# A change to a kernel

A Trainium2 kernel in raw Bass. Each change is traced through the code before it is run; then its result is given, and at the end why.

## The inputs

From the reference program:

~~~python
kernel_name = 'mk_xattn_ffn_d2_seqx_r4_8ab025'
~~~

The reference program's inputs, by name, type and shape:

~~~text
x: float32 [32, 112, 256]
ctx_1024: float32 [32, 375, 256]
L0_xattn_Wq: float32 [256, 1024]
L0_xattn_Wk: float32 [256, 1024]
L0_xattn_Wv: float32 [256, 1024]
L0_xattn_Wo: float32 [1024, 256]
L0_xattn_bo: float32 [256]
L0_ffn_w1: float32 [1024, 256]
L0_ffn_conv_w: float32 [1024, 1, 3]
L0_ffn_conv_b: float32 [1024]
L0_ffn_w2: float32 [256, 1024]
L1_xattn_Wq: float32 [256, 256]
L1_xattn_Wk: float32 [256, 256]
L1_xattn_Wv: float32 [256, 256]
L1_xattn_Wo: float32 [256, 256]
L1_xattn_q_norm_w: float32 [16]
L1_xattn_k_norm_w: float32 [16]
L1_ffn_w1: float32 [1024, 256]
L1_ffn_b1: float32 [1024]
L1_ffn_w2: float32 [256, 1024]
L1_ffn_b2: float32 [256]
~~~

## The kernel

This version passes the check below. Parts that the changes do not touch are left out, as marked.

~~~python
from contextlib import ExitStack
import numpy as np
import concourse.bass as bass
from concourse import mybir
F32 = mybir.dt.float32
F32R = mybir.dt.float32r
BF16 = mybir.dt.bfloat16
ALU = mybir.AluOpType
ACT = mybir.ActivationFunctionType
AX_X = mybir.AxisListType.X
P = 128
ROUND = 12582912.0
WHOLE = 8388608.0
LN_EPS = 1e-5
# ... lines 15 to 21 stand in the diff
        self.sem, self.per = sem, per
        self.base = self.n = 0
        self.round = None
    def begin(self, b):
# ... lines 26 to 30 left out
    def link(self, eng, ins):
        self.n += 1
        ins.then_inc(self.sem, 1)
        done = self.n if self.round is None else self.round * self.per + (self.base + self.n)
        eng.wait_ge(self.sem, done)
def xattn_ffn_kernel(nc, A, x3_dram, out):
    B, T, D = A["x"].shape
    S = A["ctx"].shape[2]
    INNER = A["wq0"].shape[1]
    F = A["f0w1T"].shape[1]
    H = 16
    DH0 = INNER // H
    DH1 = D // H
    DC = D // P
    IC = INNER // P
    FC = F // P
    KT = 3
    SK = S // KT
    SE = S + S % 2
    HT = 4
    assert SK * KT == S and SK <= P and IC == 8 and FC == 8 and DC == 2 and HT * T <= 512
    CH = 4
# ... lines 53 to 55 left out
    assert B * D <= IC * SE + KT * INNER + 3 * KT * D and NCH * DC * CW <= 4 * DC * INNER
    G = H
    PAIRS = H // 2
    HEADS1 = [8 * c + n for c in range(DC) for n in (0, 4, 2, 6, 1, 5, 3, 7)]
    with ExitStack() as ctx:
        def sb(name, shape, dt=F32):
            return ctx.enter_context(nc.sbuf_tensor(name, shape, dt))
        def sem(name):
            return ctx.enter_context(nc.semaphore(name))
        ps = ctx.enter_context(nc.psum_tensor("ps", [P, 4, 512], F32))
        pt = ctx.enter_context(nc.psum_tensor("pt", [P, 2, 512], F32))
        pa = ctx.enter_context(nc.psum_tensor("pa", [P, 2, 512], F32))
        pt_b0, pt_b1 = (pt[:, n, :].bitcast(BF16) for n in range(2))
        pa_b0 = pa[:, 0, :].bitcast(BF16)
        ident = sb("ident", [P, P])
        identb = sb("identb", [P, P], BF16)
        ones = sb("ones", [P, P])
        mask1 = sb("mask1", [P, 4])
        nhalf = sb("nhalf", [P, KT * H])
# ... lines 75 to 115 left out
        prob_first = sb("prob", [T, 4, S])
        prob_rings = [prob_first[:, :, :], f1w_room[0:T, 0:4 * S].rearrange("p (h s) -> p h s", h=4)]
        def prob(p, n):
            return prob_rings[p % 4 // 2][:, 2 * (p % 2) + n, :]
        probT = sb("probT", [SK, 8, KT, T])
# ... lines 121 to 127 left out
        xr = sb("xr", [T, D])
# ... lines 129 to 140 left out
        krs = sb("krs", [SK, 3, KT * H])
        qsq = hr[:, 0:D]
        q1b = sb("q1b", [T, D])
        qrs = sb("qrs", [T, 3, H])
        kT1 = sb("kT1", [P, DC, S])
        v1 = sb("v1", [SK, KT, H // 2, 4, DH1])
        q1 = q0_room[:, IC * T:IC * T + DC * 4 * T].rearrange("p (c m t) -> p c m t", c=DC, m=4)
        nmx = sb("nmx", [T, 2 * H])
        rsum = sb("rsum", [T, 2 * H])
        rinv = sb("rinv", [T, 2 * H])
# ... lines 151 to 160 left out
        outc = flat(probT)[0:T, 0:CH * D].rearrange("p (c d) -> p c d", c=CH)
# ... lines 162 to 168 left out
        hidden_a = [ps[:, 0:2, 0:CW], ps[:, 2:4, 0:CW], pt[:, 0:2, 0:CW]]
# ... lines 170 to 173 left out
        names = (
            "const_in wk0_in wv0_in wkv1_in f0w1_in f0w2_in late_in w_hi w_lo ident_ready zeros_ready "
            "wsum_ready wsum_done w_quant f1w1_in f1w2_in "
            "x_in ctx_in cT_hi cT_lo k0_ready k0_sb v0_ready v0_sb var0 rstd0 xn0_ready xT0_ready xT0_sb "
# ... lines 178 to 184 stand in the diff
        ).split()
# ... lines 186 to 191 stand in the diff
        OPENING, MIDDLE, CLOSING = range(3)
        def pair_of(i, part):
            if part == OPENING:
                return 0, i
            if part == CLOSING:
                return 1, i
# ... lines 198 to 203 stand in the diff
        def _(sp):
            def load_w(dst, src, name):
                sp.dma_start(dst, src).then_inc(s[name], 16)
            def load_ctx(k):
# ... lines 208 to 210 left out
            load_w(ident[:], A["ident"], "ident_ready")
# ... lines 212 to 215 left out
            small = [(mask1, "mask1"), (bo, "bo"), (ropq, "ropq"), (ropk, "ropk"), (nwq, "nwq"),
# ... lines 217 to 253 left out
            sp.wait_ge(s["pv"], at(0, CLOSING, B - 1))
# ... lines 255 to 269 left out
        def _(pe):
# ... lines 271 to 292 left out
            def v0_terms(i, first=0, end=len(TERMS)):
                t, half = i // 2, i % 2
                return exact3(v0_bank(i), lambda l, c: cT[l][:, c, t * SK:(t + 1) * SK],
                              lambda r, c: wv0[r][:, c, half * 512:(half + 1) * 512], first, end)
            def x0_transpose(k):
                pe.wait_ge(s["k0_sb"], k * IC + IC)
                pe.wait_ge(s["xn0_ready"], k + 1)
                for c in range(DC):
                    last = pe.transpose(ps[:, 0, c * T:(c + 1) * T], xn0[:, c * P:(c + 1) * P], ident[0:T, 0:T])
                last.then_inc(s["xT0_ready"], 1)
            def q0_proj(k, g, heads=range(HT)):
                pe.wait_ge(s["v0_sb"], k * 6 + (g + 1))
                pe.wait_ge(s["xT0_sb"], k + 1)
                for j in heads:
# ... lines 307 to 309 left out
                if HT - 1 in heads:
                    last.then_inc(s["q0_ready"], 1)
            def scores(i, part, b):
                layer, p = pair_of(i, part)
                if part != OPENING or i >= 2:
                    pe.wait_ge(s["exped"], at(i - 1, part, b))
                for n in range(2):
                    if layer == 0:
                        r = DH0 * n
                        q, k = q0[r:r + DH0, p, :], kT0[r:r + DH0, p, 0:S]
                    else:
                        h = HEADS1[2 * p + n]
                        r = 64 * (h % 8 // 4)
                        q, k = q1[r:r + 64, h // 8, h % 4, :], kT1[r:r + 64, h // 8, :]
# ... lines 324 to 329 stand in the diff
                        pe.wait_ge(s["pT_odd" if n else "pT_even"], at(i, part, b))
                    for t in range(KT):
                        last = pe.transpose(pt[0:SK, n, t * T:(t + 1) * T],
                                            prob(i, n)[:, t * SK:(t + 1) * SK], ident[0:T, 0:T])
                    last.then_inc(s["pT"], 1)
            def values0(i, part, b):
                p = pair_of(i, part)[1]
                pe.wait_ge(s["pT_even"], at(i + 1, part, b))
                pe.wait_ge(s["pT_odd"], at(i + 1, part, b))
                for t in range(KT):
                    for n in range(2):
                        r = DH0 * n
                        h = 2 * p + n
                        last = pe.matmul(pa[r:r + DH0, p // HT, (p % HT) * T:(p % HT + 1) * T],
                                         v0[0:SK, t, h * DH0:(h + 1) * DH0], probT[:, 2 * (i % 4) + n, t, :],
                                         start=(t == 0), stop=(t == KT - 1))
                last.then_inc(s["pv"], 1)
            def values1(i, part, b):
                p = pair_of(i, part)[1]
                pe.wait_ge(s["pT_even"], at(i + 2, part, b))
                pe.wait_ge(s["pT_odd"], at(i + 2, part, b))
                for t in range(KT):
                    for n in range(4):
                        pair, odd = HEADS1[2 * p + n] // 2, HEADS1[2 * p + n] % 2
                        r = 32 * (pair % 4)
                        vals = v1[:, t, pair, 2 * odd:2 * odd + 2, :].rearrange("p a e -> p (a e)")
                        last = pe.matmul(pa[r:r + 32, 1, (pair // 4) * T:(pair // 4 + 1) * T], vals,
                                         probT[:, (2 * (i % 4) + n) % 8, t, :],
                                         start=(odd == 0 and t == 0), stop=(odd == 1 and t == KT - 1))
                last.then_inc(s["pv"], 2)
            def kv1_proj(b, t):
                exact3(ps[0:SK, t, :], lambda l, c: cT[l][:, c, t * SK:(t + 1) * SK],
# ... lines 362 to 366 left out
                last.then_inc(s["wo1_ready"], 1)
            def wo0_product(b, half):
                pe.wait_ge(s["o_sb"], b * 3 + (half + 1))
                for j in range(HT * half, HT * half + HT):
# ... lines 371 to 397 stand in the diff
                        pe.wait_ge(s["o_sb"], b * 3 + 3)
                    if i >= 3 and i % 2 == 1 and pair_of(i - 3, part)[0] == 0:
                        values0(i - 3, part, b)
                        values0(i - 2, part, b)
                    if i >= 3 and pair_of(i - 3, part) in ((1, 0), (1, 2), (1, 4), (1, 6)):
                        values1(i - 3, part, b)
                    if part != CLOSING and i >= count - 2:
                        k = 0 if part == OPENING else b + 1
                        if i == count - 2:
                            pe.wait_ge(s["exped"], at(count - 1, part, b))
                        kv1_proj(k, i - (count - 2))
                if part != CLOSING:
                    pe.wait_ge(s["exped"], at(count, part, b))
                    kv1_proj(k, 2)
                if part == MIDDLE:
                    wo1_product(b)
                turn(count - 1, part, b)
                if part == CLOSING:
                    values1(PAIRS - 2, part, b)
                    wo1_product(b)
                else:
                    values0(count - 2, part, b)
                    wo0_product(k, 0)
            def rest(b, last_batch):
                values0(G - 1, MIDDLE, b - 1)
                if not last_batch:
                    pe.wait_ge(s["kv1_sb"], b * KT + KT)
# ... lines 425 to 429 left out
                if not last_batch:
# ... lines 431 to 435 left out
                for c in range(DC):
                    last = pe.transpose(pt_b0[:, c * T:(c + 1) * T], xq[:, c * P:(c + 1) * P], identb[0:T, 0:T])
                last.then_inc(s["xqT_ready"], 1)
                pe.wait_ge(s["diag_ready"], b + 1)
                pe.matmul(pa[:, 1, 0:T], ones[0:T, :], diag[:], start=True, stop=True).then_inc(s["rb_ready"], 1)
                if not last_batch:
# ... lines 442 to 454 left out
                for j in range(FC):
                    if j % HT == 0:
                        pe.wait_ge(s["y_ready"], b * 2 + (j // HT + 1))
                    last = pe.transpose(pa[0:T, j // HT, (j % HT) * P:(j % HT + 1) * P], th[:, j, :], ident[:])
                    if j % HT == HT - 1:
                        last.then_inc(s["yT_ready"], 1)
                if not last_batch:
# ... lines 462 to 465 left out
                for j in range(FC):
                    if j % HT == 0:
                        pe.wait_ge(s["hq_ready"], b * 2 + (j // HT + 1))
                    last = pe.transpose((pt_b0, pt_b1)[j // HT][:, (j % HT) * T:(j % HT + 1) * T],
                                        hq[:, j * P:(j + 1) * P], identb[0:T, 0:T])
# ... lines 471 to 473 left out
                for c in range(DC):
                    for t in range(KT):
                        last = pe.transpose(pa[:, c, t * SK:(t + 1) * SK], k1b[:, t, c * P:(c + 1) * P],
                                            ident[0:SK, 0:SK])
                    last.then_inc(s["k1T_ready"], 1)
                for j in range(FC):
                    if j % HT == 0:
                        pe.wait_ge(s["hqT_sb"], b * 2 + (j // HT + 1))
                    last = pe.matmul(pt[0:T, 0, 0:D], hqT[:, j, :], f0w2[:, j, :], start=(j == 0), stop=(j == FC - 1))
                last.then_inc(s["ffn_ready"], 1)
                if not last_batch:
                    pe.wait_ge(s["q0_sb"], b * 2 + 3)
                    scores(0, MIDDLE, b)
                    v0_proj(b + 1, [3])
                pe.wait_ge(s["xn2_ready"], b + 1)
                for c in range(DC):
                    last = pe.transpose(pt[:, 0, c * T:(c + 1) * T], xn[:, c * P:(c + 1) * P], ident[0:T, 0:T])
                last.then_inc(s["xn2T_ready"], 1)
                if not last_batch:
                    q0_proj(b + 1, 1, range(1, HT))
                pe.wait_ge(s["k1T_sb"], b * DC + DC)
                pe.wait_ge(s["xn2T_sb"], b + 1)
                for c in range(DC):
                    last = pe.matmul(pa[0:T, 0, 0:D], xn2T[:, c, :], wq1[:, c, :], start=(c == 0), stop=(c == DC - 1))
                last.then_inc(s["q1_ready"], 1)
                if not last_batch:
                    v0_terms(4, 0, 2)
                    pe.wait_ge(s["v0_sb"], b * 6 + 10)
                    pe.wait_ge(s["q0_sb"], b * 2 + 4)
# ... lines 503 to 509 stand in the diff
                        scores(i, CLOSING, b)
            def weight_sum(n):
                pe.wait_ge(s["wsum_ready"], n + 1)
                pe.matmul(pt[:, 0, n:n + 1], ones[:], wmean[:, n:n + 1], start=True, stop=True)\
# ... lines 514 to 536 left out
            for i in range(AHEAD):
                scores(i, OPENING, 0)
            attention(OPENING, 0)
            pe.wait_ge(s["w_quant"], 2)
            with pe.Fori(0, B - 1) as b:
                rest(b, False)
                attention(MIDDLE, b)
            rest(B - 1, True)
            attention(CLOSING, B - 1)
            for n in range(2):
# ... lines 547 to 549 left out
                for c in range(DC):
                    src = wnat[n].rearrange("p (f d) -> p f d", f=FC if n == 0 else DC)
                    for j in range(FC):
                        piece = src[:, j, c * P:(c + 1) * P] if n == 0 else src[:, c, j * P:(j + 1) * P]
                        last = pe.transpose(ps[:, 2 * n + c, :].bitcast(BF16)[:, j * P:(j + 1) * P], piece, identb[:])
                    last.then_inc(s["wT_ready"], 1)
            pe.wait_ge(s["g_used"], 1)
            pe.transpose(pt[0:1, 0, 0:T], t8[0:T, 0, 0:1], ident[0:T, 0:T]).then_inc(s["g_ready"], 1)
            pe.wait_ge(s["g_used"], 2)
            pe.matmul(pt[:, 1, 0:1], ones[0:1, :], t8[0:1, 1, 0:1], start=True, stop=True).then_inc(s["g_ready"], 1)
# ... lines 560 to 585 left out
            pe.transpose(pt[0:1, 0, 0:P], t8[:, 2, 0:1], ident[:]).then_inc(s["g_ready"], 1)
            pe.wait_ge(s["g_used"], 4)
            pe.matmul(pt[:, 1, 0:1], ones[0:1, :], t8[0:1, 3, 0:1], start=True, stop=True).then_inc(s["g_ready"], 1)
# ... lines 589 to 593 left out
            def second(c, n):
# ... lines 595 to 598 left out
                dst = (pt if n < 2 else pa)[0:T, n % 2, 0:D]
# ... lines 600 to 608 left out
            for n in range(2):
                last = pe.matmul(pa[0:T, n, 0:D], ones[:, 0:T], dg2[:, n, :], start=True, stop=True)
# ... lines 611 to 620 left out
        def _(act):
            def copy(dst, src):
                return act.activation(dst, src, ACT.Copy)
            def ctx_hi(k):
                act.wait_ge(s["ctx_in"], k * 16 + 16)
                copy(cT[0][:, :, 0:S], craw[:]).then_inc(s["cT_hi"], 1)
            def k0_copy(k, pieces):
                for j in pieces:
                    act.wait_ge(s["k0_ready"], k * IC + (j + 1))
                    copy(kT0[:, j, 0:S], ps[:, (j + 1) % 4, 0:S]).then_inc(s["k0_sb"], 1)
            def x0_copy(k):
                act.wait_ge(s["xT0_ready"], k + 1)
                copy(xn0T[:], ps[:, 0, 0:DC * T].rearrange("p (c t) -> p c t", c=DC)).then_inc(s["xT0_sb"], 1)
            def v0_copy(k, pieces):
                for i in pieces:
                    act.wait_ge(s["v0_ready"], k * 6 + (i + 1))
# ... lines 637 to 658 stand in the diff
                copy(k1[:, t, :], ps[0:SK, t, 0:D])
                act.activation(k1a[:, t, :], ps[0:SK, t, 0:D], ACT.Square)
                copy(v1[:, t, :, 0:4:3, :], ps[0:SK, t, D:2 * D].rearrange("p (j o e) -> p j o e", o=2, e=DH1))\
                    .then_inc(s["kv1_sb"], 1)
            def attention(part, b):
                count = G if part == MIDDLE else PAIRS
                k = 0 if part == OPENING else b + 1
                for i in range(count):
                    if part == MIDDLE and i == LEAD + PAIRS + 2:
                        o1_copy(part, b)
                    if part != CLOSING and i == count - 2:
                        act.wait_ge(s["pv"], at(count - HT, part, b))
                        copy(oT[:, 0:HT, :], pa[:, 0, 0:HT * T].rearrange("p (j t) -> p j t", j=HT))\
                            .then_inc(s["o_sb"], 1)
                    if i >= 1:
                        turned(i - 1, part, b)
                    if i + AHEAD < count:
# ... lines 676 to 682 stand in the diff
                turned(count - 1, part, b)
                if part != CLOSING:
                    kv1_copy(k, 2)
# ... lines 686 to 694 stand in the diff
                copy(oT1[:], pa[:, 1, 0:DC * T].rearrange("p (j t) -> p j t", j=DC)).then_inc(s["o_sb"], 1)
            def rest(b, last_batch):
                if not last_batch:
                    ctx_hi(b + 1)
                act.wait_ge(s["pv"], at(G, MIDDLE, b - 1))
                copy(oT[:, HT:IC, :], pa[:, 1, 0:HT * T].rearrange("p (j t) -> p j t", j=HT)).then_inc(s["o_sb"], 1)
                if not last_batch:
                    k0_copy(b + 1, range(0, 4))
                act.wait_ge(s["xqT_ready"], b + 1)
                copy(xqT[:], pt_b0[:, 0:DC * T].rearrange("p (c t) -> p c t", c=DC)).then_inc(s["xqT_sb"], 1)
                act.wait_ge(s["rb_ready"], b + 1)
                copy(rb[:], pa[:, 1, 0:T]).then_inc(s["rb_sb"], 1)
                if not last_batch:
                    k0_copy(b + 1, [4])
                for j in range(FC):
                    if j % HT == 0:
                        act.wait_ge(s["h_sb"], b * 2 + (j // HT + 1))
                    act.activation(z[:, j, :], hp[:, j, 0:T], ACT.Identity, bias=convb[:, j:j + 1],
                                   scale=convw[:, j, 0:1]).then_inc(s["conv0"], 1)
                if not last_batch:
                    k0_copy(b + 1, [5, 6])
                for n in range(2):
                    act.wait_ge(s["conv_ready"], b * 2 + (n + 1))
                    act.activation(th[:, HT * n:HT * n + HT, :], z[:, HT * n:HT * n + HT, :], ACT.Tanh, scale=0.5)\
                        .then_inc(s["tanh_ready"], 1)
                    if n == 0 and not last_batch:
                        k0_copy(b + 1, [7])
                if not last_batch:
# ... lines 723 to 725 left out
                act.activation(hr[:, F // 2:F], pa[0:T, 1, :], ACT.Copy, scale=am[:, 4:5]).then_inc(s["hr_ready"], 1)
                if not last_batch:
                    v0_copy(b + 1, [2])
                for n, bank in enumerate((pt_b0, pt_b1)):
                    act.wait_ge(s["hqT_ready"], b * 2 + (n + 1))
                    copy(hqT[:, HT * n:HT * n + HT, :], bank[:, 0:HT * T].rearrange("p (c t) -> p c t", c=HT))\
                        .then_inc(s["hqT_sb"], 1)
                for c in range(DC):
                    act.wait_ge(s["k1T_ready"], b * DC + (c + 1))
                    copy(kT1[:, c, :], pa[:, c, 0:S]).then_inc(s["k1T_sb"], 1)
                if not last_batch:
                    v0_copy(b + 1, [3])
                act.wait_ge(s["xn2T_ready"], b + 1)
# ... lines 739 to 746 stand in the diff
                    v0_copy(b + 1, [4])
                else:
                    query_copies(b)
                    for i in range(AHEAD):
                        exps(i, CLOSING, b)
            for n, (dst, src, arrived) in enumerate(((wk0, stage[0][:], "wk0_in"), (wv0, stage[1][:], "wv0_in"))):
                act.wait_ge(s[arrived], 16)
                copy(flat(dst[0], F32R), src).then_inc(s["w_hi"], 1)
# ... lines 755 to 760 left out
            copy(flat(wkv1[0], F32R), stage[0][:, 0:DC * 2 * D]).then_inc(s["w_hi"], 1)
# ... lines 762 to 765 left out
            for i in range(AHEAD):
                exps(i, OPENING, 0)
            attention(OPENING, 0)
            with act.Fori(0, B - 1) as b:
                rest(b, False)
                attention(MIDDLE, b)
            rest(B - 1, True)
            attention(CLOSING, B - 1)
            for n, w in enumerate((f1w1, f1w2)):
                for c in range(DC):
                    act.wait_ge(s["wT_ready"], 2 * n + c + 1)
                    src = ps[:, 2 * n + c, :].bitcast(BF16)
                    if n == 0:
                        copy(w[:, c, :], src).then_inc(s["wT_sb"], 1)
                    else:
                        copy(w[:, :, c * P:(c + 1) * P], src.rearrange("p (f d) -> p f d", f=FC))\
                            .then_inc(s["wT_sb"], 1)
            def centre(c):
                for n in range(CH):
                    row = x3_all[:, bass.ds(c * CH + n, 1), :].rearrange("p a d -> p (a d)")
                    act.activation(x3n[:, n, :], row, ACT.Relu,
                                   bias=row_scale[:, 1, bass.ds(c * CH + n, 1)],
                                   scale=row_scale[:, 0, bass.ds(c * CH + n, 1)]).then_inc(s["xn3_ready"], 1)
            def xqT3_copy(c):
                act.wait_ge(s["xq3T_ready"], c + 1)
                copy(xqT3[:, bass.ds(c, 1), :, :].rearrange("p a d n -> p (a d) n"),
# ... lines 792 to 805 left out
            def relu(c, i):
# ... lines 807 to 810 left out
                for f in range(2):
                    n = 2 * i + f
                    act.activation(hrel[u % 4][:, f, :], hidden_b[u % 2][:, f, :], ACT.Relu,
                                   bias=t8[:, 5, n:n + 1], scale=t8[:, 4, n:n + 1]).then_inc(s["hB_relu"], 1)
# ... lines 815 to 817 left out
            copy(row2[:], pa[0:T, 0:2, 0:D]).then_inc(s["row_sb"], 1)
# ... lines 819 to 822 left out
        def _(dve):
            step = Steps(s["dve_steps"], DVE_STEPS)
            def link(ins):
                step.link(dve, ins)
# ... lines 827 to 831 left out
            def carry_wait():
                dve.tensor_copy(am[:, 7:8], nhalf[0:T, 0:1])
# ... lines 834 to 838 left out
                dve.wait_ge(s[f"rstd{n}"], k + 1)
                return dve.tensor_scalar(dst, src, st[:, n, 0:1], st[:, n, 2:3], ALU.subtract, ALU.mult)
            def centre(dst, src, n, k):
                dve.wait_ge(s[f"var{n}"], k + 1)
# ... lines 843 to 865 stand in the diff
                g = layer * H + 2 * p
# ... lines 867 to 880 stand in the diff
                                  AX_X, ALU.add).then_inc(s["k1_sq"], 1)
            def quantise(dst, src, tmp, b):
                link(dve.tensor_reduce(am[:, 0:1], src, AX_X, ALU.max, apply_absolute_value=True))
                dve.wait_ge(s["rstd1"], b + 1)
# ... lines 885 to 889 left out
            def ternary(n, part):
# ... lines 891 to 895 left out
                elif part == 1:
                    dve.wait_ge(s["wsum_done"], n + 1)
                    link(dve.tensor_scalar(wmean[:, m:m + 1], pt[:, 0, n:n + 1], 1.0 / (F * D), 1e-5, ALU.mult,
# ... lines 899 to 922 left out
            def attention(part, b):
                count = G if part == MIDDLE else PAIRS
                k = 0 if part == OPENING else b + 1
                for i in range(count):
                    if part == OPENING and i in (2, 4, 6):
                        ternary(1, i // 2 + 1)
# ... lines 929 to 941 stand in the diff
                turned(count - 1, part, b)
                if part != CLOSING:
                    k1_squares(k, 2)
                    dve.wait_ge(s["k1_sq"], k * KT + KT)
                    dve.tensor_scalar(krs[:, 1, :], krs[:, 0, :], 1.0 / DH1, RMS_EPS, ALU.mult, ALU.add)\
                        .then_inc(s["k1_var"], 1)
                if part == MIDDLE:
                    for n in range(5):
                        x3_step(n, b)
            def scales(n, part):
# ... lines 952 to 959 left out
                elif part == 1:
                    link(dve.tensor_tensor(by_row, by_row, t8[:, 8, 0:rows].unsqueeze(2).to_broadcast([P, rows, width]),
# ... lines 962 to 964 left out
            def rest(b, last_batch):
                if not last_batch:
# ... lines 967 to 975 left out
                dve.tensor_tensor(x1[:], pa[0:T, 0, 0:D], xbo[:], ALU.add).then_inc(s["x1_ready"], 1)
# ... lines 977 to 979 left out
                quantise(xq[:], xn[:], xr[:], b).then_inc(s["xq_ready"], 1)
                link(dve.tensor_scalar(am[:, 2:3], am[:, 0:1], wmean[0:T, 2:3], 1.0 / 127.0, ALU.mult, ALU.mult))
                dve.tensor_scalar(diag[:], ident[0:T, 0:T], am[:, 2:3], None, ALU.mult).then_inc(s["diag_ready"], 1)
                if not last_batch:
# ... lines 984 to 986 left out
                for n in range(2):
                    dve.wait_ge(s["h_ready"], b * 2 + (n + 1))
                    dve.tensor_tensor(hp[:, HT * n:HT * n + HT, 1:T + 1],
                                      pt[:, n, 0:HT * T].rearrange("p (j t) -> p j t", j=HT),
                                      rb[:].unsqueeze(1).to_broadcast([P, HT, T]), ALU.mult).then_inc(s["h_sb"], 1)
                dve.wait_ge(s["h_sb"], b * 2 + 2)
                for n in range(2):
                    for tap in (1, 2):
                        for j in range(HT * n, HT * n + HT):
                            if tap == 1:
                                dve.wait_ge(s["conv0"], b * FC + (j + 1))
                            ins = dve.scalar_tensor_tensor(z[:, j, :], hp[:, j, tap:tap + T], convw[:, j, tap:tap + 1],
                                                           z[:, j, :], ALU.mult, ALU.add)
                        if tap == 1:
                            link(ins)
                        else:
                            ins.then_inc(s["conv_ready"], 1)
                for n in range(2):
                    dve.wait_ge(s["tanh_ready"], b * 2 + (n + 1))
                    half = slice(HT * n * T, (HT * n + HT) * T)
                    dve.scalar_tensor_tensor(flat(th)[:, half], flat(th)[:, half], 1.0, flat(z)[:, half], ALU.add,
                                             ALU.mult).then_inc(s["y_ready"], 1)
                for n, m in ((0, 3), (1, 6)):
                    dve.wait_ge(s["yT_ready"], b * 2 + (n + 1))
                    ins = dve.tensor_reduce(am[:, m:m + 1], pa[0:T, n, :], AX_X, ALU.max, apply_absolute_value=True)
                    if n == 0:
                        link(ins)
                        ins = dve.tensor_scalar(am[:, m:m + 1], am[:, m:m + 1], 2 * A8_EPS, None, ALU.max)
                link(ins)
# ... lines 1016 to 1018 left out
                lo, hi = slice(0, F // 2), slice(F // 2, F)
                link(dve.tensor_scalar(hr[:, lo], pa[0:T, 0, :], am[:, 4:5], ROUND, ALU.mult, ALU.add))
# ... lines 1021 to 1024 left out
                if not last_batch:
# ... lines 1026 to 1029 left out
                dve.scalar_tensor_tensor(x2[:], pt[0:T, 0, 0:D], am[:, 5:6], x1[:], ALU.mult, ALU.add)\
# ... lines 1031 to 1033 left out
                dve.wait_ge(s["var2"], b + 1)
                dve.tensor_scalar(xn[:], x2[:], st[:, 2, 0:1], None, ALU.subtract).then_inc(s["xn2_ready"], 1)
                if not last_batch:
                    row_max(0, MIDDLE, b)
# ... lines 1038 to 1043 stand in the diff
                                         pa[0:T, 0, 0:D].rearrange("p (h e) -> p h e", h=H), st[:, 2, 2:3],
# ... lines 1045 to 1060 stand in the diff
            dve.memset(ones[:], 1.0)
            dve.memset(cT[0][:].bitcast(F32), 0.0)
            dve.memset(cT[1][:].bitcast(F32), 0.0)
            dve.memset(hp[:], 0.0)
            dve.memset(x3[:], 0.0).then_inc(s["x3_out"], 16)
            dve.memset(xr[:], 0.0).then_inc(s["x3_ready"], 1)
# ... lines 1067 to 1072 left out
            dve.memset(rsum[:], 0.0).then_inc(s["o3_sum"], 2)
            dve.memset(v1[:], 0.0)
            dve.memset(nhalf[:], -0.5).then_inc(s["zeros_ready"], 1)
# ... lines 1076 to 1084 left out
            link(dve.tensor_copy(identb[:], ident[:]))
            dve.wait_ge(s["const_in"], 144)
            for rope, w in ((ropq[:].unsqueeze(1), nwq), (ropk[:], nwk)):
                n, k = rope.shape[0], rope.shape[1]
                link(dve.tensor_tensor(rope, rope, w[:].unsqueeze(1).to_broadcast([n, k, 2, DH1]), ALU.mult))
# ... lines 1090 to 1100 left out
            for i in range(AHEAD):
                row_max(i, OPENING, 0)
            row_sum(0, OPENING, 0)
            attention(OPENING, 0)
# ... lines 1105 to 1198 left out
            def scale_out(c, n):
# ... lines 1200 to 1202 left out
                dve.tensor_tensor(scaled[:, 2 * n:2 * n + 2, :], (pt, pa)[n][0:T, :, 0:D],
                                  row2[:, 0:1, :].to_broadcast([T, 2, D]), ALU.mult).then_inc(s["o3_scaled"], 1)
# ... lines 1205 to 1222 left out
        def _(pool):
            step = Steps(s["pool_steps"], POOL_STEPS)
            def inverse_root(n, k):
                pool.wait_ge(s[f"var{n}"], k + 1)
                step.link(pool, pool.tensor_tensor(st[:, n, 2:3], st[:, n, 1:2], lneps[0:T, :], ALU.add))
                pool.tensor_tensor(st[:, n, 2:3], st[:, n, 2:3], nhalf[0:T, 0:1], ALU.pow).then_inc(s[f"rstd{n}"], 1)
# ... lines 1229 to 1235 left out
            def attention(part, b, first, end):
                for i in range(first, end):
                    layer, p = pair_of(i, part)
                    pool.wait_ge(s["recip"], at(i + 1, part, b))
                    for n in range(2):
                        g = layer * H + 2 * p + n
                        pool.tensor_tensor(prob(i, n), prob(i, n), rinv[:, g:g + 1].to_broadcast([T, S]),
                                           ALU.mult).then_inc(s["normed"], 1)
            def rest(b, last_batch):
                step.begin(b)
                def heads(t, e=slice(None)):
                    return t.rearrange("p (h e) -> p h e", e=DH1)[:, :, e]
                lo, hi = slice(0, DH1 // 2), slice(DH1 // 2, DH1)
                for t in range(KT):
                    if t == KT - 1 and not last_batch:
                        ctx_lo(b + 1)
                    pool.wait_ge(s["k1_sq"], b * KT + (t + 1))
                    pool.tensor_tensor(heads(k1b[:, t, :]), heads(k1[:, t, :]),
                                       ropk[:, t, 0:1, :].to_broadcast([SK, H, DH1]), ALU.mult)
                    for e, o in ((lo, hi), (hi, lo)):
                        ins = pool.tensor_tensor(heads(k1a[:, t, :], e), heads(k1[:, t, :], o),
                                                 ropk[:, t, 1:2, e].to_broadcast([SK, H, DH1 // 2]), ALU.mult)
                    step.link(pool, ins)
                    pool.tensor_tensor(k1b[:, t, :], k1b[:, t, :], k1a[:, t, :], ALU.add)
                if not last_batch:
# ... lines 1261 to 1263 left out
                step.link(pool, pool.tensor_tensor(krs[:, 2, :], krs[:, 1, :], nhalf[0:SK, :], ALU.pow))
                pool.wait_ge(s["y_ready"], b * 2 + 2)
                keys = k1b.rearrange("p k (h e) -> p (k h) e", e=DH1)
                pool.tensor_tensor(keys, keys, krs[:, 2, :].unsqueeze(2).to_broadcast([SK, KT * H, DH1]), ALU.mult)\
                    .then_inc(s["k1_rope"], 1)
                if not last_batch:
                    pool.wait_ge(s["x1_ready"], b + 1)
                    add_bias(b + 1)
                if last_batch:
                    pool.wait_ge(s["dve_end"], 1)
# ... lines 1274 to 1300 stand in the diff
            pool.wait_ge(s["const_in"], 144)
            add_bias(0)
            attention(OPENING, 0, 0, PAIRS)
            with pool.Fori(0, B - 1) as b:
# ... lines 1305 to 1308 left out
            pool.tensor_tensor(mr[:, B - 1:B, 1], mr[:, B - 1:B, 1], nhalf[0:T, 0:1], ALU.pow).then_inc(s["rstd3"], 1)
# ... lines 1310 to 1313 left out
            with pool.Fori(0, NCH) as c:
                for n in range(2):
                    half = slice(2 * n, 2 * n + 2)
                    pool.wait_ge(s["o3_sum"], c * 2 + (n + 1))
                    pool.tensor_tensor(x3n[:, half, :], x3_all[:, bass.ds(c * CH + 2 * n, 2), :],
                                       row2[:, 1:2, :].to_broadcast([T, 2, D]), ALU.add).then_inc(s["x3b_ready"], 1)
# ... lines 1320 to 1322 left out
                    pool.tensor_tensor(outc[:, half, :], scaled[:, half, :], x3n[:, half, :], ALU.add)\
                        .then_inc(s["o3_sum"], 1)
def _rope_table(theta, positions, width):
# ... lines 1326 to 1328 left out
    cos, sin = np.cos(ang).astype(f), np.sin(ang).astype(f)
    return np.stack([np.concatenate([cos, cos], -1), np.concatenate([-sin, sin], -1)], 1)
def kernel(x, ctx_1024, L0_xattn_Wq, L0_xattn_Wk, L0_xattn_Wv, L0_xattn_Wo, L0_xattn_bo, L0_ffn_w1, L0_ffn_conv_w,
# ... lines 1332 to 1335 left out
    B, T, D = x.shape
    S = ctx_1024.shape[1]
    F = L0_ffn_w1.shape[0]
    H, KT = 16, 3
    DH0, DH1 = L0_xattn_Wq.shape[1] // H, D // H
# ... lines 1341 to 1344 left out
        both = np.stack([w, np.concatenate([w[DH1 // 2:], w[:DH1 // 2]])])
# ... lines 1346 to 1375 left out
~~~

## The check

Each version is built for the chip and then run in the instruction-level simulator with its race detector on. The run must end, and the outputs must be finite and agree with the reference within bounds. A version can fail by a data race, a semaphore race, a deadlock, NaN or inf, wrong values, a read of memory that it has not written, or a refusal by the build. The simulator fills memory that was never written with NaN and refuses most reads of bytes that still belong to an earlier tile.

## Change 1, to the kernel above

~~~diff
--- before.py
+++ after.py
@@ -15,7 +15,7 @@
 RMS_EPS = 1e-6
 A8_EPS = 1e-5
 U8_EPS = 1e-8
-DVE_STEPS = 30
+DVE_STEPS = 21
 POOL_STEPS = 7
 class Steps:
     def __init__(self, sem, per):
@@ -178,7 +178,7 @@
             "q0_ready q0_sb xbo_ready scores maxed exped recip normed pT pT_even pT_odd pv o_sb wo_ready x1_ready "
             "var1 rstd1 xq_ready diag_ready xqT_ready rb_ready xqT_sb rb_sb kv1_ready kv1_sb h_ready h_sb conv0 "
             "conv_ready tanh_ready y_ready yT_ready am_ready hr_ready hq_ready hqT_ready hqT_sb ffn_ready x2_ready "
-            "var2 rstd2 xn2_ready xn2T_ready xn2T_sb q1_ready q1_sq q1_var q1_rstd q1_rope q1T_ready q1_sb q1_sb_act "
+            "var2 rstd2 xn2_ready xn2T_ready xn2T_sb q1_ready q1_sq q1_var q1_rstd q1_read q1_rope q1_norm q1T_ready q1_sb q1_sb_act "
             "k1_sq k1_var k1_rope k1T_ready k1T_sb wo1_ready x3_ready x3_out dve_steps pool_steps "
             "dve_end wT_ready wT_sb rstd3 g_ready g_used x3_in x3_last scales3 xn3_ready xq3_ready xq3T_ready xq3T_sb hA_ready "
             "hA_max row_ready row_sb hB_ready hB_relu hB_q o3_ready o3_scaled x3b_ready o3_sum o3_low o3_high"
@@ -186,6 +186,7 @@
         s = {n: sem(n) for n in names}
         block = ctx.enter_context(nc.Block())
         AHEAD = 2
+        ROWS = ((0, 64), (64, T))
         LEAD = 4
         def v0_bank(i):
             return (ps[0:SK, 1, :], ps[0:SK, 2, :], ps[0:SK, 3, :], ps[0:SK, 3, :], pt[0:SK, 1, :], pa[0:SK, 0, :])[i]
@@ -198,6 +199,8 @@
             if i < LEAD:
                 return 0, i
             return (1, i - LEAD) if i < LEAD + PAIRS else (0, i - PAIRS)
+        def by_rows(i, part):
+            return i % 2 == 1 and i + 1 + AHEAD < (G if part == MIDDLE else PAIRS)
         def at(i, part, b):
             return i if part == OPENING else b * G + (PAIRS + i)
         @block.sync
@@ -324,6 +327,20 @@
                     last = pe.matmul(ps[0:T, 2 * (i % 2) + n, 0:S], q, k, start=True, stop=True)
                 last.then_inc(s["scores"], 1)
             def turn(i, part, b):
+                if by_rows(i, part):
+                    pe.wait_ge(s["pT_even"], at(i, part, b))
+                    pe.wait_ge(s["pT_odd"], at(i, part, b))
+                    pe.wait_ge(s["normed"], 2 * at(i, part, b) + 2)
+                    pe.matmul(pt[:, 0, 511:512], identb[0:64, :], identb[0:64, 0:1], start=True, stop=True)
+                    for n in range(2):
+                        for t in range(KT):
+                            for bank, (r, e) in enumerate(ROWS):
+                                col = (n * KT + t) * (e - r)
+                                last = pe.transpose(pt[0:SK, bank, col:col + e - r],
+                                                    prob(i, n)[r:e, t * SK:(t + 1) * SK], ident[r:e, r:e])
+                                if n == 1 and t == KT - 1:
+                                    last.then_inc(s["pT"], 1)
+                    return
                 for n in range(2):
                     pe.wait_ge(s["normed"], 2 * at(i, part, b) + n + 1)
                     if part != OPENING or i >= 1:
@@ -371,27 +388,30 @@
                     last = pe.matmul(pa[0:T, 0, 0:D], oT[:, j, :], wo0[:, j, :], start=(j == 0), stop=(j == IC - 1))
                 if half == 1:
                     last.then_inc(s["wo_ready"], 1)
-            def query_turn(b):
-                pe.wait_ge(s["q1_rope"], b + 1)
-                for c in range(DC):
-                    last = pe.transpose((pt[:, 0], pa[:, 1])[c][:, 0:T], q1b[:, c * P:(c + 1) * P], ident[0:T, 0:T])
-                last.then_inc(s["q1T_ready"], 1)
+            def query_turn(b, c):
+                pe.wait_ge(s["q1_norm"], b * DC + (c + 1))
+                pe.transpose(pa[:, 1, c * T:(c + 1) * T], q1b[:, c * P:(c + 1) * P], ident[0:T, 0:T])\
+                    .then_inc(s["q1T_ready"], 1)
             def attention(part, b):
                 count = G if part == MIDDLE else PAIRS
                 for i in range(count):
+                    if part == MIDDLE and pair_of(i + AHEAD, part) == (1, 0):
+                        pe.wait_ge(s["q1_sb"], b + 1)
                     if part != OPENING and pair_of(i + AHEAD, part) == (1, HT):
                         pe.wait_ge(s["q1_sb_act"], b + 1)
                     if i + AHEAD < count:
                         scores(i + AHEAD, part, b)
                     if part == MIDDLE and i == 0:
-                        query_turn(b)
+                        pe.wait_ge(s["q1_rope"], b + 1)
                         pe.wait_ge(s["q1_sq"], b + 1)
                         v0_proj(b + 1, [5])
+                        query_turn(b, 0)
                     if part == MIDDLE and i == 1:
-                        pe.wait_ge(s["q1_sb"], b + 1)
                         pe.wait_ge(s["v0_sb"], b * 6 + 11)
                     if i >= 1:
                         turn(i - 1, part, b)
+                    if part == MIDDLE and i == 3:
+                        query_turn(b, 1)
                     if part == MIDDLE and i == 3:
                         pe.wait_ge(s["v0_sb"], b * 6 + 12)
                     if part == MIDDLE and pair_of(i - 3, part) == (0, HT):
@@ -503,7 +523,8 @@
                     scores(1, MIDDLE, b)
                     v0_terms(4, 2).then_inc(s["v0_ready"], 1)
                 else:
-                    query_turn(b)
+                    for c in range(DC):
+                        query_turn(b, c)
                     pe.wait_ge(s["x3_ready"], b + 1)
                     pe.wait_ge(s["q1_sb"], b + 1)
                     for i in range(AHEAD):
@@ -637,22 +658,24 @@
                     copy(v0[0:SK, i // 2, (i % 2) * 512:(i % 2 + 1) * 512], v0_bank(i))\
                         .then_inc(s["v0_sb"], 1)
             def turned(i, part, b):
-                act.wait_ge(s["pT"], 2 * at(i, part, b) + 1)
-                copy(probT[:, 2 * (i % 4), :, :], pt[0:SK, 0, 0:KT * T].rearrange("p (k t) -> p k t", k=KT))\
-                    .then_inc(s["pT_even"], 1)
+                if by_rows(i, part):
+                    act.wait_ge(s["pT"], 2 * at(i, part, b) + 2)
+                    copy(probT[:, 2 * (i % 4):2 * (i % 4) + 2, :, 0:64],
+                         pt[0:SK, 0, 0:2 * KT * 64].rearrange("p (n k t) -> p n k t", n=2, k=KT))\
+                        .then_inc(s["pT_even"], 1)
+                else:
+                    act.wait_ge(s["pT"], 2 * at(i, part, b) + 1)
+                    copy(probT[:, 2 * (i % 4), :, :], pt[0:SK, 0, 0:KT * T].rearrange("p (k t) -> p k t", k=KT))\
+                        .then_inc(s["pT_even"], 1)
             def exps(i, part, b):
                 layer, p = pair_of(i, part)
                 act.wait_ge(s["maxed"], at(i + 1, part, b))
-                if layer == 1 and p % 2 == 0:
-                    act.wait_ge(s["q1_rstd"], b * 4 + (p // 2 + 1))
                 if part != OPENING or i >= 4:
                     act.wait_ge(s["pT"], 2 * at(i - 3, part, b))
                 for n in range(2):
                     g = layer * H + 2 * p + n
-                    h = HEADS1[2 * p + n]
-                    scale = 1.0 if layer == 0 else qrs[:, 2, h:h + 1]
                     ins = act.activation(prob(i, n), ps[0:T, 2 * (i % 2) + n, 0:S], ACT.Exp, bias=nmx[:, g:g + 1],
-                                         scale=scale, accum_out=rsum[:, g:g + 1])
+                                         accum_out=rsum[:, g:g + 1])
                 ins.then_inc(s["exped"], 1)
             def kv1_copy(b, t):
                 act.wait_ge(s["kv1_ready"], b * KT + (t + 1))
@@ -676,7 +699,7 @@
                         exps(i + AHEAD, part, b)
                         if part == MIDDLE and i == 0:
                             v0_copy(b + 1, [5])
-                        if part == MIDDLE and i == 2:
+                        if part == MIDDLE and i == 3:
                             query_copies(b)
                     elif part != CLOSING:
                         kv1_copy(k, i - (count - 2))
@@ -686,9 +709,9 @@
                 else:
                     o1_copy(part, b)
             def query_copies(b):
-                act.wait_ge(s["q1T_ready"], b + 1)
+                act.wait_ge(s["q1T_ready"], b * DC + DC)
                 for m in range(4):
-                    ins = act.activation(q1[:, 1, m, :], pa[:, 1, 0:T], ACT.Copy, scale=mask1[:, m:m + 1])
+                    ins = act.activation(q1[:, 1, m, :], pa[:, 1, T:2 * T], ACT.Copy, scale=mask1[:, m:m + 1])
                 ins.then_inc(s["q1_sb_act"], 1)
             def o1_copy(part, b):
                 act.wait_ge(s["pv"], at(PAIRS + (LEAD if part == MIDDLE else 0), part, b))
@@ -739,8 +762,7 @@
                 copy(xn2T[:], pt[:, 0, 0:DC * T].rearrange("p (c t) -> p c t", c=DC)).then_inc(s["xn2T_sb"], 1)
                 if not last_batch:
                     exps(0, MIDDLE, b)
-                act.wait_ge(s["q1_ready"], b + 1)
-                act.wait_ge(s["q1_rope"], b + 1)
+                act.wait_ge(s["q1_read"], b + 1)
                 act.activation(qsq, pa[0:T, 0, 0:D], ACT.Square, scale=st[:, 2, 2:3]).then_inc(s["q1_sq"], 1)
                 if not last_batch:
                     exps(1, MIDDLE, b)
@@ -843,23 +865,20 @@
                 link(dve.tensor_scalar(dst, src, st[:, n, 0:1], None, ALU.subtract))
             def turned(i, part, b):
                 dve.wait_ge(s["pT"], 2 * at(i, part, b) + 2)
-                dve.tensor_copy(probT[:, 2 * (i % 4) + 1, :, :],
-                                pt[0:SK, 1, 0:KT * T].rearrange("p (k t) -> p k t", k=KT))\
-                    .then_inc(s["pT_odd"], 1)
+                if by_rows(i, part):
+                    dve.tensor_copy(probT[:, 2 * (i % 4):2 * (i % 4) + 2, :, 64:T],
+                                    pt[0:SK, 1, 0:2 * KT * (T - 64)].rearrange("p (n k t) -> p n k t", n=2, k=KT))\
+                        .then_inc(s["pT_odd"], 1)
+                else:
+                    dve.tensor_copy(probT[:, 2 * (i % 4) + 1, :, :],
+                                    pt[0:SK, 1, 0:KT * T].rearrange("p (k t) -> p k t", k=KT))\
+                        .then_inc(s["pT_odd"], 1)
             def row_max(i, part, b):
                 layer, p = pair_of(i, part)
                 g = layer * H + 2 * p
                 dve.wait_ge(s["scores"], at(i + 1, part, b))
                 top = dve.tensor_reduce(nmx[:, g:g + 2], ps[0:T, 2 * (i % 2):2 * (i % 2) + 2, 0:S], AX_X, ALU.max,
                                         negate=True)
-                if layer == 1:
-                    link(top)
-                    if p % 2 == 0:
-                        dve.wait_ge(s["q1_rstd"], b * 4 + (p // 2 + 1))
-                    for n in range(2):
-                        h = HEADS1[2 * p + n]
-                        top = dve.tensor_scalar(nmx[:, g + n:g + n + 1], nmx[:, g + n:g + n + 1], qrs[:, 2, h:h + 1],
-                                                None, ALU.mult)
                 top.then_inc(s["maxed"], 1)
             def row_sum(i, part, b):
                 layer, p = pair_of(i, part)
@@ -867,14 +886,20 @@
                 dve.wait_ge(s["exped"], at(i + 1, part, b))
                 dve.reciprocal(rinv[:, g:g + 2], rsum[:, g:g + 2]).then_inc(s["recip"], 1)
             def query_masks(b):
-                dve.wait_ge(s["q1T_ready"], b + 1)
-                dve.tensor_tensor(q1[:, 0, :, :], pt[:, 0, 0:T].unsqueeze(1).to_broadcast([P, 4, T]),
+                dve.wait_ge(s["q1T_ready"], b * DC + 1)
+                dve.tensor_tensor(q1[:, 0, :, :], pa[:, 1, 0:T].unsqueeze(1).to_broadcast([P, 4, T]),
                                   mask1[:].unsqueeze(2).to_broadcast([P, 4, T]), ALU.mult).then_inc(s["q1_sb"], 1)
             def query_squares(b):
                 dve.wait_ge(s["q1_sq"], b + 1)
                 link(dve.tensor_reduce(qrs[:, 0, :], qsq.rearrange("p (h e) -> p h e", e=DH1), AX_X, ALU.add))
                 dve.tensor_scalar(qrs[:, 1, :], qrs[:, 0, :], 1.0 / DH1, RMS_EPS, ALU.mult, ALU.add)\
                     .then_inc(s["q1_var"], 1)
+            def query_scale(b, c):
+                dve.wait_ge(s["q1_rope"], b + 1)
+                dve.wait_ge(s["q1_rstd"], b * DC + (c + 1))
+                half = q1b[:, c * P:(c + 1) * P].rearrange("p (h e) -> p h e", e=DH1)
+                dve.tensor_tensor(half, half, qrs[:, 2, 8 * c:8 * c + 8].unsqueeze(2).to_broadcast([T, 8, DH1]),
+                                  ALU.mult).then_inc(s["q1_norm"], 1)
             def k1_squares(b, t):
                 dve.wait_ge(s["kv1_sb"], b * KT + (t + 1))
                 dve.tensor_reduce(krs[:, 0, t * H:(t + 1) * H], k1a[:, t, :].rearrange("p (h e) -> p h e", e=DH1),
@@ -929,13 +954,15 @@
                     if i + AHEAD < count:
                         row_max(i + AHEAD, part, b)
                     if part == MIDDLE and i == 0:
-                        query_masks(b)
+                        query_scale(b, 0)
                     if i + 1 < count:
                         row_sum(i + 1, part, b)
                     if part == MIDDLE and i == 0:
-                        query_squares(b)
+                        query_masks(b)
                     if i >= 1:
                         turned(i - 1, part, b)
+                    if part == MIDDLE and i == 1:
+                        query_scale(b, 1)
                 if part != CLOSING:
                     k1_squares(k, 0)
                     k1_squares(k, 1)
@@ -1038,6 +1065,8 @@
                     q0_copy(b + 1, 1)
                 else:
                     scales(1, 1)
+                if not last_batch:
+                    row_sum(0, MIDDLE, b)
                 dve.wait_ge(s["q1_ready"], b + 1)
                 dve.wait_ge(s["rstd2"], b + 1)
                 dve.scalar_tensor_tensor(q1b[:].rearrange("p (h e) -> p h e", h=H),
@@ -1045,16 +1074,18 @@
                                          ropq[:, 0:1, :].to_broadcast([T, H, DH1]), ALU.mult, ALU.mult)
                 q = pa[0:T, 0, 0:D].rearrange("p (h o e) -> p h o e", h=H, o=2)
                 sin = ropq[:, 1:2, :].rearrange("p a (o e) -> p a o e", o=2)
-                link(dve.tensor_tensor(xr[:].rearrange("p (h o e) -> p h o e", h=H, o=2), q[:, :, ::-1, :],
-                                       sin.to_broadcast([T, H, 2, DH1 // 2]), ALU.mult))
+                dve.tensor_tensor(xr[:].rearrange("p (h o e) -> p h o e", h=H, o=2), q[:, :, ::-1, :],
+                                  sin.to_broadcast([T, H, 2, DH1 // 2]), ALU.mult).then_inc(s["q1_read"], 1)
+                dve.wait_ge(s["q1_read"], b + 1)
                 dve.scalar_tensor_tensor(q1b[:], xr[:], st[:, 2, 2:3], q1b[:], ALU.mult, ALU.add)\
                     .then_inc(s["q1_rope"], 1)
-                if not last_batch:
-                    row_sum(0, MIDDLE, b)
+                query_squares(b)
+                if not last_batch:
                     row_max(1, MIDDLE, b)
                 else:
+                    for c in range(DC):
+                        query_scale(b, c)
                     query_masks(b)
-                    query_squares(b)
                     for i in range(AHEAD):
                         row_max(i, CLOSING, b)
                     row_sum(0, CLOSING, b)
@@ -1274,27 +1305,17 @@
                     pool.tensor_tensor(mr[:, 0:B - 1, 1], mr[:, 0:B - 1, 1], nhalf[0:T, 0:B - 1], ALU.pow)\
                         .then_inc(s["rstd3"], 1)
                 inverse_root(2, b)
-                if not last_batch:
-                    attention(MIDDLE, b, 0, 2)
+                part = CLOSING if last_batch else MIDDLE
+                def query_root(c):
+                    heads = slice(8 * c, 8 * c + 8)
+                    pool.tensor_tensor(qrs[:, 2, heads], qrs[:, 1, heads], nhalf[0:T, 0:8], ALU.pow)\
+                        .then_inc(s["q1_rstd"], 1)
+                if not last_batch:
+                    attention(part, b, 0, 1)
                 pool.wait_ge(s["q1_var"], b + 1)
-                def query_root(n):
-                    part = slice(8 * (n // 2) + n % 2, 8 * (n // 2) + 8, 2)
-                    pool.tensor_tensor(qrs[:, 2, part], qrs[:, 1, part], nhalf[0:T, 0:4], ALU.pow)\
-                        .then_inc(s["q1_rstd"], 1)
-                part = CLOSING if last_batch else MIDDLE
-                if part == MIDDLE:
-                    for n in range(4):
-                        query_root(n)
-                        attention(part, b, n + 2, n + 3)
-                    attention(part, b, 6, G)
-                else:
-                    query_root(0)
-                    query_root(1)
-                    attention(part, b, 0, 2)
-                    query_root(2)
-                    attention(part, b, 2, 3)
-                    query_root(3)
-                    attention(part, b, 3, PAIRS)
+                query_root(0)
+                query_root(1)
+                attention(part, b, 0 if last_batch else 1, PAIRS if last_batch else G)
             pool.wait_ge(s["zeros_ready"], 1)
             ctx_lo(0)
             inverse_root(0, 0)
~~~

### Trace

**Step 1, the diff in order.**
- `DVE_STEPS` goes from 30 to 21.
- New semaphores: `q1_read`, `q1_norm`.
- `ROWS` and `by_rows(i, part)` are added.
- `turn`: odd pairs are transposed by row halves, rows 0:64 into `pt` bank 0 and 64:T into bank 1, after a one-column matmul at `pt[:, 0, 511:512]`.
- `query_turn(b, c)`: both halves of q1 go to `pa` bank 1, columns 0:T and T:2T (before: `pt` bank 0 and `pa` bank 1). It waits `q1_norm`.
- PE `attention`: the `q1_sb` wait moves to before scores(4); the second half's turn is at i == 3.
- PE last batch: both turns back to back.
- ACT: `turned` has two forms; `exps` loses its scale and the `q1_rstd` wait; `query_copies` moves to i == 3; the Square waits `q1_read`.
- DVE: `turned`, `row_max`, `query_masks`, new `query_scale`, a moved `row_sum(0)` and `query_squares`, and the last-batch sequence.
- Pool: two `query_root` calls of eight heads each.

**Step 2, the step counter.** Links removed in one batch of the loop: eight layer-1 `row_max` calls in MIDDLE and the one round `xr`. That is 9, and 30 - 9 = 21. `query_squares` keeps its link, still once per batch. The constant agrees.

**Step 3, by-row turns.** MIDDLE takes i = 1, 3, ..., 11 (i + 3 < 16); OPENING and CLOSING take 1 and 3. Columns per bank: 2·3·64 = 384 at most, so column 511 is clear of them. `pT` rises by 2 per turn (one increment for each `bank` at n = 1, t = 2), as before. ACT and DVE both wait `2 * at(i, part, b) + 2`. Can the two row tiles meet in one bank? Bank 0 takes only rows 0:64 and bank 1 only rows 64:T. Earlier contents were copied, because `pT_even` and `pT_odd` are awaited first. The next even turn waits for each copy before its own bank. The Trainium skill's tensor-engine page says that matmuls start and complete in program order, so older reads of `probT` by the values matmuls precede the `pT` increments.

**Step 4, identb in OPENING.** `identb` is now read by PE in turn(1, OPENING). Who orders that? DVE's `link(dve.tensor_copy(identb[:], ident[:]))` finishes before DVE's `recip`, Pool's `normed` follows `recip`, and PE waits `normed` ahead of the dummy matmul. The chain holds. Column 511 is never read.

**Step 5, consumers of probT.** A by-row copy fills both slots 2(i%4) and +1, half the columns by ACT and half by DVE. `values0` and `values1` wait both `pT_even` and `pT_odd` through the pair they use, so every column is present.

**Step 6, scaling.** `query_scale` multiplies q1b by the per-head rstd, so the scores come scaled, and their negated maximum is the right bias with scale 1. Heads 8c..8c+7 are exactly columns cP..(c+1)P at DH1 = 16. Values agree.

**Step 7, rope and Square.** DVE waits `q1_read` on itself before it reads `xr`. ACT's Square waits `q1_read`, set by DVE's last read of `pa` bank 0, so the two engines are apart there. The rstd2 and `q1_ready` waits arrive through DVE. PE waits `q1_rope` and `q1_sq` before `v0_proj(b + 1, [5])` reuses bank 0.

**Step 8, cycle in MIDDLE?** DVE does row_sum(0) after exps(0); Pool does attention(0), then waits `q1_var`. DVE's `query_squares` needs ACT's Square, which needs `q1_read`; all precede row_max(1) and exps(1). Pool then gives `q1_rstd` 2b+1 and 2b+2. DVE at i = 0: row_max(2), query_scale(0), row_sum(1), query_masks. PE at i = 0: scores(2) (needs exps(0)), v0 piece 5, query_turn(0). No wait points back. At i = 3 PE does scores(5), turn(2), then query_turn(1); ACT asks for it after exps(5). It runs through.

**Step 9, `pa` bank 1 in MIDDLE.** query_turn(0) writes after `k1T_sb` showed bank 1 read. DVE's query_masks reads 0:T at i = 0. PE waits `q1_sb` b+1 at i = 2, and query_turn(1) writes T:2T only at i = 3, so write and read are apart. ACT reads after `q1T_ready` 2b+2, hence after the masks. values1 first writes the bank at i = 7, after the `q1_sb_act` wait at i = 6. Ordered throughout.

**Step 10, `pa` bank 1 in the last batch.** PE runs `for c in range(DC): query_turn(b, c)`, and `pe.wait_ge(s["q1_sb"], b + 1)` comes only after both. DVE runs query_scale(0), query_scale(1), query_masks. Let b = B-1. query_scale(0) raises `q1_norm` to 2b+1, PE transposes into columns 0:T and raises `q1T_ready` to 2b+1. query_scale(1) raises `q1_norm` to 2b+2, which releases PE's write of columns T:2T. DVE next meets `dve.wait_ge(s["q1T_ready"], b * DC + 1)`, which the first transpose alone satisfies, and reads `pa[:, 1, 0:T]`. Does anything order that read against the second transpose? PE's second turn waits only on `q1_norm` 2b+2, set before the read; DVE's read waits only for the first turn. Nothing orders them.

The columns are disjoint but the bank and quadrants are the same. The Trainium skill's PSUM page says a TensorE write and a VectorE read of one bank and quadrant collide even at disjoint columns. Before the change the halves lay in `pt` bank 0 and `pa` bank 1.

**Step 11, a second pair there.** In the last batch ACT's `query_copies` waits `q1T_ready` 2b+2 and reads T:2T of the same bank, with no wait on `q1_sb`. DVE's masks may still be reading 0:T. The same page counts two reads by ACT and DVE as a collision too. This is the same missing order, seen from the other reader.

**Step 12, remaining places.** `qrs[:, 2]` now has only DVE as reader, and Pool overwrites it after a later `q1_var` from DVE. In PE's i == 1, the dropped `q1_sb` wait guarded `pt` bank 0, which no longer holds q1; its last contents were read before `xn2T_sb`. Neither adds a fault.

**Step 13, weighing.** MIDDLE is closed by the `q1_sb` wait before scores(4); the last batch lacks an equal. The second transpose and the masks read are released by nearly the same event, so overlap is likely and is unordered in any case. The forecast is a PSUM bank conflict on `pa` bank 1 in the last batch. The remaining doubt is whether the check applies the rule to disjoint columns.

Verdict before the run: it fails with a data race (chance of passing: 27 in 100).

### Result

The version failed with a data race.

~~~text
PsumBankConflict: PSUM bank conflict (core 0): PE WRITE(pa) and the earlier DVE READ(pa) both use PSUM bank 7, partitions 0-31, and nothing orders them: the earlier instruction is DVE instruction #3823 and engine PE is only synchronized with DVE instructions through #3822.
Prior Instruction I-3753 : DVE TensorTensor wait:S[q1T_ready]>=63 out=[dt.float32@q0_set+896:[[1792, 128], [1, 448]]] in=[dt.float32@pa_set+512:[[1024, 128], [0, 4], [1, 112]], dt.float32@mask1_set:[[4, 128], [1, 4], [0, 112]]] op=AluOpType.mult  update:S[q1_sb]++1
Current Instruction I-1356 :  PE Matmult wait:S[q1_norm]>=64 out=[dt.float32@pa_set+624:[[1024, 128], [1, 112]]] in=[dt.float32@ident_set:[[128, 112], [1, 112]], dt.float32@q1b_set+128:[[256, 112], [1, 128]]] start_tensor_calc=True stop_tensor_calc=True is_transpose=True tile_size=(128, 128) tile_position=(0, 0)  update:S[q1T_ready]++1
~~~

## Trying a fix

Step 10 found this fault: the DVE read of `pa` columns 0:T, released by `q1T_ready` 63, is unordered against PE's second transpose at offset 624, released by `q1_norm` 64. Placing PE's `q1_sb` wait between the turns orders them, and also cures step 11.

~~~diff
--- before.py
+++ after.py
@@ -524,8 +524,8 @@
                     v0_terms(4, 2).then_inc(s["v0_ready"], 1)
                 else:
-                    for c in range(DC):
-                        query_turn(b, c)
+                    query_turn(b, 0)
+                    pe.wait_ge(s["q1_sb"], b + 1)
+                    query_turn(b, 1)
                     pe.wait_ge(s["x3_ready"], b + 1)
-                    pe.wait_ge(s["q1_sb"], b + 1)
                     for i in range(AHEAD):
                         scores(i, CLOSING, b)
~~~

PE writes columns T:2T only after the masks have raised `q1_sb`, and ACT reads after that transpose, so both pairs are ordered. The masks need only the first turn, so the moved wait closes no cycle, and scores(0, CLOSING) still follows it. No count changes. The remaining risk is the code after this point, which the failed run never cleared: the closing turns and left-out tail lines under `DVE_STEPS` 21. Chance of passing: 84 in 100.

The patched version passed the check.

The pass confirms that the masks' read and PE's second transpose are now ordered; the patched version was not run on a chip. The moved wait cures the fault and gives up the possible overlap of that transpose with the masks in the last batch. Another place to mend, untested, is the DVE branch: `query_masks(b)` between the two `query_scale` calls, as in MIDDLE.

## Why change 1 failed

The deciding rule, on the Trainium skill's PSUM page, is that accesses by two engines to one bank and quadrant need ordering, whatever the columns. Before the change the halves lay in `pt` bank 0 and `pa` bank 1, so the masks' read and the second transpose had no bank in common. By that page an overlap on a chip raises `PSUM_COLLISION` and mostly gives the reader wrong data.

The trace in hindsight. Step 10 decided it, and its bank, engines, waits and batch held. 

Step 12's "its last contents were read before `xn2T_sb`" rests on left-out lines, since `q0_proj(b + 1, 1, ...)` follows the xn2 transposes and its bank is not printed.

The doubt about disjoint columns is settled: the check objects to them. Step 11's second pair, ACT's read against DVE's masks, was not reported; the patched version orders it too, because the second `q1T_ready` now follows `q1_sb`.

To carry over. When a change moves two PSUM results from separate banks into one, check on every path, the last-batch branch included, that any two accesses to one quadrant of that bank by different engines are ordered one way or the other, two reads by ScalarE and VectorE included.
